# A change to a kernel

A Trainium2 kernel in raw Bass. Each change is traced through the code before it is run; then its result is given, and at the end why.

## The inputs

From the reference program:

~~~python
kernel_name = 'mk_metaformer_d1_conv_nchw384_r2_755444'
~~~

The reference program's inputs, by name, type and shape:

~~~text
x: float32 [16, 192, 32, 32]
L0_conv_weight: float32 [192, 1, 7, 7]
L0_ffn_W1: float32 [768, 192]
L0_ffn_b1: float32 [768]
L0_ffn_W2: float32 [192, 768]
L0_ffn_b2: float32 [192]
~~~

## The kernel

This version passes the check below. Parts that the changes do not touch are left out, as marked.

~~~python
import concourse.bass as bass
from concourse import mybir
from contextlib import ExitStack
F32 = mybir.dt.float32
F16 = mybir.dt.float16
ALU = mybir.AluOpType
ACT = mybir.ActivationFunctionType
AX = mybir.AxisListType
RMAX = bass.bass_isa.ReduceOp.max
P = 128
B, C, H, W = 16, 192, 32, 32
PIX = H * W
HID = 4 * C
KS, PAD = 7, 3
GROUPS = 5
C1 = C - P
HALF = PIX // 2
QTR = HALF // 2
RB = 4
NB = H // RB
NN = B * NB
PAIRS = B // 2
SG = 16
NSG = C // SG
BLK = NN * SG
CG, CU = 4, 2
NCG, NCU = C // CG, C // CU
UW = 64
WW = 3 * CU * P
XSC = 16.0
QB, QEPS = 128.0, 1e-5
CLIP = 127.99999237060547
MT = HID // P
MH = MT // 2
RP1 = HID // GROUPS // 3
RP2 = C // GROUPS
FT = (B // GROUPS * GROUPS) * 2
GT = FT // GROUPS
OW = HALF + QTR
WTN = (3 * HID + MT * C) // 2
PREP = 14
ARENA = 52544
YR, Y2R = 9, 8
YC = 3
KEPT = 4
LAGA = GT
LAGH = LAGA + 1
LAG2 = LAGH + 1
LAGE = LAG2 + 1
LAGF = LAGE + GT
MH = MT // 2
VBLK = {k: (0, 1, 2, 3, 8, 9, 10) if k < PAIRS - 2 else tuple(range(9)) for k in range(PAIRS)}
BATCH = ((0, 2), (2, 6), (6, 10), (10, 12), (12, 15))
BSTEP = (-2, -1, 0, 1, 2)
FREED = {3: 2, 4: 3, 5: 3, 6: 4, 7: 5, 8: 5}
FIRST = 12
BUFS = [u % 4 if u < FIRST else (4, 5, 0, 1, 2, 3)[(u - FIRST) % 6] for u in range(NCU)]
def build(nc, x, cw, w1, b1, w2, b2, out):
    ctx = ExitStack()
    with ctx:
        arena = ctx.enter_context(nc.sbuf_tensor("arena", [P, ARENA], F32))
        def view(at, words, dt=F32):
            v = arena[:, at:at + words]
            return v if dt == F32 else v.bitcast(dt)
        def sb(name, shape, dt=F32):
            return ctx.enter_context(nc.sbuf_tensor(name, shape, dt))
        def sem(name):
            return ctx.enter_context(nc.semaphore(name))
        kz_d = nc.dram_tensor("kz_d", (RB, NCU, 3 * CU * UW * RB), F32).ap()
        park_d = nc.dram_tensor("park_d", (2 * (B - KEPT), P, RB * C), F32).ap()
        X1 = view(0, NN * C).rearrange("p (n c) -> p n c", n=NN)
        XB = NN * C
        XN = view(XB, C * NN).rearrange("p (c n) -> p c n", c=C)
        R = XB + C * NN
        PW = 3 * PIX
        nat = [view(at, PW).rearrange("p (s n) -> p s n", s=3) for at in (XB - 2 * NB * C, R)]
        KZ = view(5 * 2 * NB * C, 6144)[0:C // 2].rearrange("p (r d s u t) -> p r d s u t", r=RB, d=3, s=2, u=UW)
        wb_at = [R + i * WW for i in range(4)] + [XB, XB + WW]
        WB = [view(at, WW).rearrange("p (d c m) -> p d c m", d=3, c=CU) for at in wb_at]
        at = XB + 2 * WW
        WT = view(at, WTN)
        W1A, W1M, W1Q = [WT[:, i * HID // 2:(i + 1) * HID // 2].bitcast(F16) for i in range(3)]
        W2T = WT[:, 3 * HID // 2:WTN].bitcast(F16).rearrange("p (m c) -> p m c", m=MT)
        at += WTN
        w1w = view(at, GROUPS * 3 * C).rearrange("p (g n) -> p g n", g=GROUPS)
        at += GROUPS * 3 * C
# ... lines 87 to 90 left out
        TT = view(XB, 2 * 3 * HALF // 2, F16).rearrange("p (r k n) -> p r k n", r=2, k=3)
        assert 3 * HALF <= 2 * WW
        at = XB + 2 * WW + WTN
        TN = view(at, 2 * RB * C).rearrange("p (r j c) -> p r j c", r=2, j=RB)
        at += 2 * RB * C
        Y2 = view(at, Y2R * OW).rearrange("p (r n) -> p r n", r=Y2R)
# ... lines 97 to 99 left out
        XL = [view(at + i * C * RB, C * RB).rearrange("p (n c) -> p n c", n=RB) for i in range(3)]
        at += 3 * C * RB
        XF = [view(at + i * C * RB, C * RB).rearrange("p (n c) -> p n c", n=RB) for i in range(2)]
        at += 2 * C * RB
        HI = view(at, MT * HALF, F16).rearrange("p (r m n) -> p r m n", r=2, m=MT)
        SA = view(at, NN * 6).rearrange("p (n k) -> p n k", n=NN)
        assert at >= XB + 7 * BLK and at + NN * 6 <= XB + 8 * BLK
        at += MT * HALF
        YB = at
        at = ARENA - 2 * P - P // 2
        assert YB + YC * MT * HALF <= at and R + PW <= at and R + 4 * WW <= at
        perm, ones, ident = view(at, P), view(at + P, P), view(at + 2 * P, P // 2, F16)
        KK = 2 * KS * KS
# ... lines 113 to 116 left out
        b2s = sb("b2s", [P, 2])
        eps = sb("eps", [P, 2])
        ST = sb("ST", [P, 2 * NB, 6])
        DF = sb("DF", [P, 2 * NB])
        SM = sb("SM", [P, NN])
        VR = sb("VR", [P, NN])
# ... lines 123 to 126 left out
        gm = sb("gm", [P, 10])
        bank = [ctx.enter_context(nc.psum_tensor(f"bank{i}", [P, 512], F32)) for i in range(8)]
# ... lines 129 to 131 left out
        t2 = [bank[2 + m // 3][:, (m % 3) * 96:(m % 3) * 96 + 95].bitcast(F16).rearrange("p (g q) -> p g q", g=GROUPS)
              for m in range(MT)]
        m1p = bank[0:2]
        m2a, m2b = bank[2], bank[3]
        tA, tB = bank[4], bank[5]
        xA, xB = bank[6], bank[7]
        consts = sem("consts"); zeroed = sem("zeroed"); ld_k = sem("ld_k"); ker_step = sem("ker_step")
        st_ker = sem("st_ker")
        ld_x = [sem(f"ld_x{i}") for i in range(2)]
        tr1 = sem("tr1"); ev_x = sem("ev_x")
# ... lines 142 to 144 left out
        ld_wb = [sem(f"ld_wb{i}") for i in range(6)]
# ... lines 146 to 150 left out
        tnv = sem("tnv"); trP = sem("trP"); trQ = sem("trQ"); thi = sem("thi"); tlo = sem("tlo")
        mm1 = sem("mm1"); ev1 = sem("ev1"); amx = sem("amx")
        gmx = sem("gmx"); gall = sem("gall"); gsc_t = sem("gsc_t"); gsc = sem("gsc")
        gelu = sem("gelu"); hiA = sem("hiA"); hiV = sem("hiV"); lo2 = sem("lo2")
        mm2 = [sem("mm2a"), sem("mm2b")]; ev2 = sem("ev2"); amx2 = sem("amx2")
        gmx2 = sem("gmx2"); gall2 = sem("gall2"); gsc2_t = sem("gsc2_t"); gsc2 = sem("gsc2")
        xps = sem("xps"); clipd = sem("clipd"); fin = sem("fin"); f15 = sem("f15")
        st_o = [sem(f"st_o{i}") for i in range(Y2R)]; st_f15 = sem("st_f15")
        block = ctx.enter_context(nc.Block())
        def x1half(h, parked):
            return X1[:, RB * h:RB * h + RB, :] if parked is None or h < 2 * KEPT else parked
        def by_rows(o):
            return o.rearrange("p (r w) -> p w r", r=RB)[:, ::-1, :]
        def yslot(u):
            r = u % YR
            at = YB + r * MT * HALF if r < YC else KEPT * NB * C + (r - YC) * MT * HALF
            return view(at, MT * HALF).rearrange("p (g n) -> p g n", n=QTR)
        def low_half(u, m0, m1):
            y = yslot(u)[:, 2 * m0:2 * m1, :].bitcast(F16)
            return y.rearrange("p g (n e) -> p g n e", e=2)[:, :, :, 0]
        def hib(u, m0, m1):
            return HI[:, u % 2, m0:m1, :].rearrange("p m (h n) -> p (m h) n", n=QTR)
        def conv_out_parts(g):
            return X1[:, :, g * CG:(g + 1) * CG], cps[g % 4][:, :].rearrange("p (c n) -> p n c", c=CG)
        def uses(u):
            return BUFS[:u + 1].count(BUFS[u])
        def user_before(u):
            return max((k for k in range(u) if BUFS[k] == BUFS[u]), default=-1)
        def mean1(k):
            return SM[:, 2 * NB * (k % 3):2 * NB * (k % 3 + 1)]
        def var1(k):
            return VR[:, 2 * NB * (k % 3):2 * NB * (k % 3 + 1)]
        def kz_rows(r):
            return [(max(0, r + 1 - RB * d), min(RB, r + 1 + KS - RB * d)) for d in range(3)]
        KZ_USED = [(1 if r == RB - 1 else 0, 2 if r == 0 else 3) for r in range(RB)]
        KER_STEPS = 7 + 2 * sum(z > a for r in range(RB) for a, z in kz_rows(r)) + 1
        def batch_of(i):
            return next(k for k, (a, z) in enumerate(BATCH) if a <= i < z)
        def taken(i):
            return batch_of(i) + 1
        @block.sync
        def _(sp):
            sp.dma_start(kraw, cw.rearrange("(p s) o a b -> p (s o) a b", s=2)).then_inc(ld_k, 16)
            def load_x(k):
                t = nat[k % 2]
                sp.dma_start(t[:, 0:2, :], x[2 * k:2 * k + 2, 0:P, :].rearrange("b c n -> c b n")).then_inc(ld_x[k % 2], 16)
                for e in range(2):
                    sp.dma_start(t[e * C1:(e + 1) * C1, 2, :], x[2 * k + e, P:C, :]).then_inc(ld_x[k % 2], 16)
            load_x(0)
            load_x(1)
            for k in range(2, PAIRS):
                sp.wait_ge(tr1, NB * (k - 1))
                load_x(k)
                if k == 3:
                    sp.wait_ge(ker_step, KER_STEPS)
                    for r, (d0, d1) in enumerate(KZ_USED):
                        sp.dma_start(kz_d[r, :, d0 * CU * UW * RB:d1 * CU * UW * RB],
                                     KZ[:, r, d0:d1, :, :, :].rearrange("p d s u t -> p (d s u t)")).then_inc(st_ker, 16)
            def load_bands(u):
                for r in range(RB):
                    d0, d1 = KZ_USED[r]
                    win = CU * UW * RB
                    src = bass.AP(kz_d.tensor, ((r * NCU + u) * 3 + d0) * win,
                                  [[RB, W], [UW * RB, CU * (d1 - d0)], [1, P]])
                    dst = WB[BUFS[u]][r * W:(r + 1) * W, d0:d1, :, :].rearrange("p d c m -> p (d c) m")
                    sp.dma_start(dst, src).then_inc(ld_wb[BUFS[u]], 16)
            sp.wait_ge(st_ker, 16 * RB)
            sp.wait_ge(tr1, NB * PAIRS)
            for u in range(NCU):
                if u >= 4:
                    sp.wait_ge(conv, 8 if BUFS[u] >= 4 and user_before(u) < 0 else user_before(u) + 1)
                load_bands(u)
            for e in range(2):
                sp.wait_ge(cev[e], NCG // 2)
            for k in range(KEPT // 2, PAIRS):
                a = 4 * (k - KEPT // 2)
                sp.dma_start(park_d[a:a + 4].rearrange("h p m -> p h m"), X1[:, 2 * NB * k:2 * NB * (k + 1), :]
                             .rearrange("p (h n) c -> p h (n c)", h=4)).then_inc(st_pk[k], 16)
            def bring_on(h):
                sp.dma_start(XL[h % 3].rearrange("p n c -> p (n c)"), park_d[h - 2 * KEPT]).then_inc(ld_l[h % 3], 16)
            def bring_back(h):
                sp.dma_start(XF[h % 2].rearrange("p n c -> p (n c)"), park_d[h - 2 * KEPT]).then_inc(ld_f[h % 2], 16)
            def store(u, slot, done):
                b, half = u // 2, u % 2
                sp.dma_start(out[b, 0:P, half * HALF:(half + 1) * HALF], Y2[:, slot, 0:HALF]).then_inc(done, 16)
                for e in range(2):
                    at = half * HALF + e * QTR
                    sp.dma_start(out[b, P:C, at:at + QTR], Y2[e * C1:(e + 1) * C1, slot, HALF:OW]).then_inc(done, 16)
# ... lines 239 to 263 left out
        def _(pool):
            def diagonal(m):
                pool.affine_select(out=m, in_=m, compare_op=ALU.not_equal, fill=1.0, base=0,
                                   pattern=[[-1, P]], channel_multiplier=1).then_inc(consts, 1)
            pool.memset(identf[:, :], 0.0).then_inc(consts, 1)
            pool.wait_ge(consts, 1)
            diagonal(identf[:, :])
            pool.memset(eps[:, 0:1], 1e-6).then_inc(consts, 1)
            pool.memset(eps[:, 1:2], 1e-5 / (XSC * XSC)).then_inc(consts, 1)
            pool.memset(view(5 * 2 * NB * C, 6144), 0.0).then_inc(zeroed, 1)
            pool.memset(ident, 0.0).then_inc(consts, 1)
            pool.wait_ge(consts, 5)
            diagonal(ident)
            pool.memset(ones, 1.0).then_inc(consts, 1)
            pool.tensor_scalar(perm.rearrange("p (w r) -> p r w", r=RB)[:, :, ::-1],
                               identf[:, :].rearrange("p (r w) -> p r w", r=RB), 1.0, None, ALU.mult).then_inc(consts, 1)
            def blanks(at, n, before):
                bufs = view(at, n * WW).rearrange("p (b d m) -> p b d m", b=n, d=3)
                pool.memset(bufs[0:W, :, 2, :], 0.0).then_inc(blank, 1)
                pool.wait_ge(blank, before + 1)
                pool.memset(bufs[P - W:P, :, 0, :], 0.0).then_inc(blank, 1)
            pool.wait_ge(tr1, NB * PAIRS)
            pool.wait_ge(consts, 8)
            blanks(R, 4, 0)
            pool.wait_ge(conv, 8)
            pool.wait_ge(blank, 2)
            blanks(XB, 2, 2)
            pool.wait_ge(blank, 4)
            for s in range(FT + LAGF):
                if 1 <= s <= FT and s % GT == 0:
                    g = s // GT - 1
                    pool.wait_ge(gmx, g + 1)
                    pool.partition_all_reduce(gm[:, 1:2], gm[:, 0:1], P, RMAX).then_inc(gall, 1)
                u = s - LAGH
                if 0 <= u < FT:
                    for e, done in enumerate((hiA, hiV)):
                        pool.wait_ge(done, u + 1)
                        pool.tensor_tensor(out=low_half(u, e * MH, (e + 1) * MH), in0=yslot(u)[:, e * MT:(e + 1) * MT, :],
                                           in1=hib(u, e * MH, (e + 1) * MH), op=ALU.subtract).then_inc(lo2, 1)
                u = s - LAGE
                if 0 <= u < FT and u % GT == GT - 1:
                    pool.wait_ge(gmx2, u // GT + 1)
                    pool.partition_all_reduce(gm[:, 7:8], gm[:, 6:7], P, RMAX).then_inc(gall2, 1)
        @block.scalar
        def _(act):
            act.dma_start(b1s[:, :], b1.rearrange("(m p) -> p m", p=P), allow_slow_non_contiguous=True).then_inc(ld_b, 16)
            act.dma_start(b2s[:, 0:1], b2[0:P].rearrange("(p o) -> p o", o=1)).then_inc(ld_b, 16)
            for e in range(2):
                act.dma_start(b2s[e * C1:(e + 1) * C1, 1:2], b2[P:C].rearrange("(p o) -> p o", o=1)).then_inc(ld_b, 16)
            act.wait_ge(consts, 4)
            def bring(k):
# ... lines 315 to 326 left out
            def deviation(k):
                act.wait_ge(var, k + 1)
                v = var1(k)
                act.activation(v, v, ACT.Sqrt, bias=eps[:, 0:1], scale=1.0 / C).then_inc(sd, 1)
            def normal1(k):
                act.wait_ge(nm, k + 1)
                for n in range(2 * NB):
                    if n not in VBLK[k]:
                        b = 2 * NB * k + n
                        last = act.activation(XN[:, :, b], X1[:, b, :], ACT.Identity, bias=mean1(k)[:, n:n + 1],
                                              scale=var1(k)[:, n:n + 1])
                last.then_inc(xnA, 1)
# ... lines 339 to 345 left out
            def conv_out(g):
                act.wait_ge(conv, 2 * (g + 1))
                dst, src = conv_out_parts(g)
                act.activation(dst, src, ACT.Copy).then_inc(cev[0], 1)
            def sign(dst, src, mean):
                act.activation(dst, src, ACT.Sign, bias=mean, scale=1.0).then_inc(prep_sign, 1)
            for g in range(0, NCG, 2):
                conv_out(g)
                if g == 24:
                    for q in range(GROUPS):
                        act.dma_start(w1w[0:RP1, q, :], w1[q * 3 * RP1:(q + 1) * 3 * RP1, :]
                                      .rearrange("(p r) c -> p (r c)", r=3)).then_inc(ld_w, 16)
                        act.dma_start(w2w[0:RP2, q, :], w2[q * RP2:(q + 1) * RP2, :]).then_inc(ld_w, 16)
                if g == 38:
                    act.wait_ge(prep_mean, 2)
# ... lines 361 to 366 left out
            def x_alone(h):
                act.wait_ge(xps, h + 1)
                act.activation(Y2[:, Y2R - 2 + h, 0:HALF], xA[:, :], ACT.Copy).then_inc(f15, 1)
                act.activation(Y2[:, Y2R - 2 + h, HALF:OW], xB[:, 0:QTR], ACT.Copy).then_inc(f15, 1)
            def deviation2(k):
                a, z = BATCH[k]
                cols = slice(a * NB, z * NB)
                act.wait_ge(var, PAIRS + k + 1)
                act.activation(VR[:, cols], VR[:, cols], ACT.Sqrt, bias=eps[:, 1:2],
                               scale=1.0 / (C * XSC * XSC)).then_inc(sd, 1)
            def token_high(h):
                if h >= 2:
                    act.wait_ge(mm1, MT * (h - 1))
                act.wait_ge(trP, h + 1)
                act.activation(TT[:, h % 2, 0, :], tA[:, :], ACT.Copy).then_inc(thi, 1)
                act.wait_ge(trQ, h + 1)
                act.activation(TT[:, h % 2, 1, :], tB[:, :], ACT.Copy).then_inc(thi, 1)
            def hidden(s, m):
                c = s * MT + m
                act.wait_ge(mm1, c + 1)
                if m == 0:
                    if s >= YR:
                        act.wait_ge(mm2[1], s - YR + 1)
                    elif s >= YC:
                        act.wait_ge(st_pk[KEPT // 2 + s - YC], 16)
                        act.wait_ge(f15, 4)
                        act.wait_ge(var, PAIRS + FREED[s])
                act.activation(yslot(s)[:, 2 * m:2 * m + 2, :], m1p[c % 2][:, :].rearrange("p (h n) -> p h n", h=2),
                               ACT.Identity, bias=b1s[:, m:m + 1], scale=1.0).then_inc(ev1, 1)
            def gelus(u, part):
                act.wait_ge(gsc, u // GT + 1)
                y = yslot(u)[:, 4 * part:4 * part + 4, :]
                act.activation(y, y, ACT.Gelu, scale=gm[:, 5:6]).then_inc(gelu, 1)
            def high(u):
                act.wait_ge(gelu, 3 * (u + 1))
                if u >= 2:
                    act.wait_ge(mm2[1], u - 1)
                act.activation(hib(u, 0, MH), yslot(u)[:, 0:MT, :], ACT.Copy).then_inc(hiA, 1)
            def result(u):
                if u >= Y2R:
                    act.wait_ge(st_o[u % Y2R], 48 * (u // Y2R))
                elif u >= Y2R - 2:
                    act.wait_ge(st_f15, 48 * (u - Y2R + 3))
                act.wait_ge(mm2[0], u + 1)
                act.activation(Y2[:, u % Y2R, 0:HALF], m2a[:, :], ACT.Identity, bias=b2s[:, 0:1], scale=1.0).then_inc(ev2, 1)
                act.wait_ge(mm2[1], u + 1)
                act.activation(Y2[:, u % Y2R, HALF:OW], m2b[:, 0:QTR], ACT.Identity, bias=b2s[:, 1:2], scale=1.0).then_inc(ev2, 1)
            for s in range(-2, FT + LAGF):
                if s == -2:
                    x_alone(0)
                    x_alone(1)
                if s == -2:
                    deviation2(0)
                u, first = s - LAGA, (s - LAGA) % GT == 0
                if 0 <= s - LAGH < FT:
                    high(s - LAGH)
                if 0 <= s - LAGE < FT:
                    result(s - LAGE)
                for m in range(MT):
                    if 0 <= s < FT:
                        hidden(s, m)
                    if m == 1 and 0 <= s + 1 < FT:
                        token_high(s + 1)
                    if m % 2 and 0 <= u < FT and not first:
                        gelus(u, m // 2)
                    for k in range(1, len(BATCH)):
                        if BSTEP[k] + 1 == s and m == 3:
                            deviation2(k)
                if 0 <= u < FT and first:
                    for part in range(3):
                        gelus(u, part)
        @block.vector
        def _(dve):
            v = nc.vector
            dve.wait_ge(ld_k, 16)
            rev = slice(None, None, -1)
            def rot(s, k):
                w = kraw[:, s, :, :]
                if k == 1:
                    return w[:, :, rev].rearrange("p a b -> p b a")
                if k == 2:
                    return w[:, rev, rev]
                return w[:, rev, :].rearrange("p a b -> p b a")
# ... lines 450 to 467 left out
            MIX = 15
            def have(kk):
                k = max(0, kk - PAIRS)
                return min(kk, PAIRS) * 2 * NB + sum(q - p for p, q in BATCH[:k]) * NB
# ... lines 472 to 481 left out
            def stats1(k):
                dve.wait_ge(ev_x, NB * (k + 1))
                if k >= 3:
                    dve.wait_ge(xnA, k - 2)
                    dve.wait_ge(xnV, k - 2)
                for n in range(2 * NB):
                    v.bn_stats(ST[:, n, :], X1[:, 2 * NB * k + n, :]).then_inc(bn, 1)
                merge(k, ST[:, 0:2 * NB, :], DF[:, 0:2 * NB], mean1(k), var1(k))
# ... lines 490 to 505 left out
            def weight_sums():
                dve.wait_ge(ld_w, 32 * GROUPS)
                v.reduce_sum(wsum[0:RP1, 0:GROUPS], w1w[0:RP1, :, :], axis=AX.X).then_inc(prep_sum, 1)
                v.reduce_sum(wsum[0:RP2, GROUPS:], w2w[0:RP2, :, :], axis=AX.X).then_inc(prep_sum, 1)
# ... lines 510 to 517 left out
            def weight_copies(part):
                dve.wait_ge(prep_t, part + 1)
                n = GROUPS * 3 * RP1
                if part == 0:
                    for dst in (W1A, W1M, W1Q):
                        v.memset(dst[:, n:], 0.0).then_inc(prep_done, 1)
                    for dst, src, ch in ((W1A, t1a, slice(0, P)), (W1Q, t1b, slice(0, P)), (W1M, t1a, slice(0, C1)),
                                         (W1M, t1b, slice(C1, P))):
                        o = dst[ch, 0:n].rearrange("p (g q r) -> p g r q", g=GROUPS, r=3)
                        i = src[ch, :].rearrange("p (g r q) -> p g r q", g=GROUPS, r=3)[:, :, :, 0:RP1]
                        v.tensor_copy(o, i).then_inc(prep_done, 1)
                else:
                    v.memset(W2T[:, :, GROUPS * RP2:], 0.0).then_inc(prep_done, 1)
                    for m in range(MT):
                        v.tensor_copy(W2T[:, m, 0:GROUPS * RP2].rearrange("p (g q) -> p g q", g=GROUPS),
                                      t2[m]).then_inc(prep_done, 1)
            def lower_statistics(a, z):
                for n in range(a, z):
                    v.bn_stats(SA[:, n, :], X1[:, n, 0:P]).then_inc(bnA, 1)
            per = NN // 8
            for g in range(NCG):
                if g % 2:
                    dve.wait_ge(conv, 2 * (g + 1))
                    dst, src = conv_out_parts(g)
                    v.tensor_copy(dst, src).then_inc(cev[1], 1)
                if g == 32:
                    for e in range(2):
# ... lines 545 to 590 left out
            def scales(k):
                a, z = BATCH[k]
                cols = slice(a * NB, z * NB)
                dve.wait_ge(sd, PAIRS + k + 1)
                v.reciprocal(VR[:, cols], VR[:, cols]).then_inc(rs, 1)
                dve.wait_ge(rs, PAIRS + k + 1)
                v.tensor_tensor(out=SM[:, cols], in0=SM[:, cols], in1=VR[:, cols], op=ALU.mult).then_inc(nm, 1)
            def normal(h):
                i, half = h // 2, h % 2
                dve.wait_ge(nm, PAIRS + taken(i))
                if i >= KEPT:
                    dve.wait_ge(ld_l[h % 3], 16 * ((h - 2 * KEPT) // 3 + 1))
                if h >= 2:
                    dve.wait_ge(trQ, h - 1)
                x1 = x1half(h, XL[h % 3])
                for jj in range(RB):
                    n = RB * h + jj
                    last = v.tensor_scalar(TN[:, h % 2, jj, :], x1[:, jj, :], VR[:, n:n + 1], SM[:, n:n + 1], ALU.mult, ALU.add)
                last.then_inc(tnv, 1)
            def token_low(h):
                t = TT[:, h % 2, :, :]
                dve.wait_ge(thi, 2 * h + 2)
                v.tensor_tensor(out=t[:, 2, :], in0=tB[:, :], in1=t[:, 1, :], op=ALU.subtract).then_inc(tlo, 1)
                dve.wait_ge(tlo, 2 * h + 1)
                v.tensor_tensor(out=t[0:C1, 1, :], in0=tA[0:C1, :], in1=t[0:C1, 0, :], op=ALU.subtract).then_inc(tlo, 1)
            def high(u):
                dve.wait_ge(gelu, 3 * (u + 1))
                if u >= 2:
                    dve.wait_ge(mm2[1], u - 1)
                v.tensor_copy(hib(u, MH, MT), yslot(u)[:, MT:2 * MT, :]).then_inc(hiV, 1)
            def largest(u):
                dve.wait_ge(ev1, MT * (u + 1))
                v.tensor_reduce(am[:, u % GT:u % GT + 1], yslot(u), AX.XY, ALU.max, apply_absolute_value=True).then_inc(amx, 1)
                if u % GT == GT - 1:
                    g = u // GT + 1
                    dve.wait_ge(amx, u + 1)
                    v.tensor_reduce(gm[:, 0:1], am[:, :], AX.X, ALU.max).then_inc(gmx, 1)
                    dve.wait_ge(gall, g)
                    v.tensor_scalar(gm[:, 2:3], gm[:, 1:2], 1.0 / XSC, QEPS, ALU.mult, ALU.add).then_inc(gsc_t, 1)
                    v.reciprocal(gm[:, 3:4], gm[:, 1:2]).then_inc(gsc_t, 1)
                    dve.wait_ge(gsc_t, 4 * g - 2)
                    v.reciprocal(gm[:, 2:3], gm[:, 2:3]).then_inc(gsc_t, 1)
                    dve.wait_ge(gsc_t, 4 * g - 1)
                    v.tensor_scalar(gm[:, 4:5], gm[:, 2:3], QB / XSC, None, ALU.mult).then_inc(gsc_t, 1)
                    dve.wait_ge(gsc_t, 4 * g)
                    if g >= 2:
                        dve.wait_ge(gelu, 3 * GT * (g - 1))
                    v.tensor_scalar(gm[:, 5:6], gm[:, 3:4], CLIP, gm[:, 4:5], ALU.mult, ALU.min).then_inc(gsc, 1)
            def largest2(u):
                dve.wait_ge(ev2, 2 * (u + 1))
                v.tensor_reduce(am2[:, u % GT:u % GT + 1], Y2[:, u % Y2R, :], AX.X, ALU.max,
                                apply_absolute_value=True).then_inc(amx2, 1)
                if u % GT == GT - 1:
                    dve.wait_ge(amx2, u + 1)
                    v.tensor_reduce(gm[:, 6:7], am2[:, :], AX.X, ALU.max).then_inc(gmx2, 1)
            def final(u):
                if u % GT == 0:
                    g = u // GT + 1
                    dve.wait_ge(gall2, g)
                    v.tensor_scalar(gm[:, 8:9], gm[:, 7:8], QEPS, None, ALU.add).then_inc(gsc2_t, 1)
                    dve.wait_ge(gsc2_t, 2 * g - 1)
                    v.reciprocal(gm[:, 8:9], gm[:, 8:9]).then_inc(gsc2_t, 1)
                    dve.wait_ge(gsc2_t, 2 * g)
                    v.tensor_scalar(gm[:, 9:10], gm[:, 8:9], QB, None, ALU.mult).then_inc(gsc2, 1)
                    dve.wait_ge(gsc2, g)
                y = Y2[:, u % Y2R, :]
                v.tensor_scalar(y, y, gm[:, 9:10], CLIP, ALU.mult, ALU.min).then_inc(clipd, 1)
                dve.wait_ge(xps, 2 + u + 1)
                dve.wait_ge(clipd, u + 1)
                v.scalar_tensor_tensor(out=y[:, 0:HALF], in0=y[:, 0:HALF], scalar=-CLIP, in1=xA[:, :], op0=ALU.max, op1=ALU.add)
                v.scalar_tensor_tensor(out=y[:, HALF:OW], in0=y[:, HALF:OW], scalar=-CLIP, in1=xB[:, 0:QTR],
                                       op0=ALU.max, op1=ALU.add).then_inc(fin, 1)
            for e in range(2):
                dve.wait_ge(cev[e], NCG // 2)
            for s in range(-2, FT + LAGF):
                for k in range(1, len(BATCH)):
                    if BSTEP[k] + 2 == s:
                        scales(k)
                if 0 <= s + 1 < FT:
                    token_low(s + 1)
                if 0 <= s - LAGH < FT:
                    high(s - LAGH)
                if s >= -1 and s + 2 < FT:
                    normal(s + 2)
                if 1 <= s <= FT:
                    largest(s - 1)
                for k in range(len(BATCH)):
                    if BSTEP[k] == s:
                        statistics(k)
                if s == -2:
                    scales(0)
                    normal(0)
                if s == -1:
                    weight_copies(1)
                if 0 <= s - LAGF < FT:
                    final(s - LAGF)
                if 0 <= s - LAGE < FT:
                    largest2(s - LAGE)
        @block.tensor
        def _(pe):
            t = nc.tensor
            pe.wait_ge(consts, 2)
            for k in range(PAIRS):
                pe.wait_ge(ld_x[k % 2], 48 * (k // 2 + 1))
                for j in range(NB):
                    n = NB * k + j
                    if n >= 8:
                        pe.wait_ge(ev_x, n - 7)
                    o = bank[n % 8][:, 0:2 * C].rearrange("p (b c) -> p b c", b=2)
                    cols = slice(j * P, (j + 1) * P)
# ... lines 701 to 741 left out
            def x_back(h, parked):
                x1 = x1half(h, parked)
                for jj in range(RB):
                    t.transpose(by_rows(xA[:, jj * P:(jj + 1) * P]), x1[:, jj, 0:P], identf[:, :])
                for jj in range(2):
                    t.transpose(by_rows(xB[:, jj * P:(jj + 1) * P]), x1[:, 2 + jj, C1:C], identf[:, :])
                for jj in range(2):
                    last = t.transpose(by_rows(xB[0:C1, jj * P:(jj + 1) * P]), x1[:, jj, P:C], identf[:, :])
                last.then_inc(xps, 1)
            def tokens(h):
                pe.wait_ge(tnv, h + 1)
                if h >= 1:
                    pe.wait_ge(tlo, 2 * h)
                for jj in range(RB):
                    last = t.transpose(by_rows(tA[:, jj * P:(jj + 1) * P]), TN[:, h % 2, jj, 0:P], identf[:, :])
                last.then_inc(trP, 1)
                for jj in range(RB):
                    last = t.transpose(by_rows(tB[:, jj * P:(jj + 1) * P]), TN[:, h % 2, jj, C1:C], identf[:, :])
                last.then_inc(trQ, 1)
            def hidden(s, m):
                c = s * MT + m
                if m == 0:
                    pe.wait_ge(tlo, 2 * s + 2)
                if c >= 2:
                    pe.wait_ge(ev1, c - 1)
                o = m1p[c % 2][:, :]
                fs = slice(m * P, (m + 1) * P)
                t.matmul(o, W1A[:, fs], TT[:, s % 2, 0, :], start=True, stop=False)
                t.matmul(o, W1M[:, fs], TT[:, s % 2, 1, :], start=False, stop=False)
                t.matmul(o, W1Q[:, fs], TT[:, s % 2, 2, :], start=False, stop=True).then_inc(mm1, 1)
            def lower(u, m):
                if m == 0 and u >= 1:
                    pe.wait_ge(ev2, 2 * u)
                if m % MH == 0:
                    pe.wait_ge(lo2, 2 * u + m // MH + 1)
                o = m2a[:, :].rearrange("p (h n) -> p h n", h=2)
                for n, src in enumerate((hib(u, m, m + 1), low_half(u, m, m + 1))):
                    last = t.matmul(o, W2T[:, m, 0:P], src, start=(m == n == 0), stop=(m == MT - 1 and n == 1))
                if m == MT - 1:
                    last.then_inc(mm2[0], 1)
            def upper(u):
                for m in range(MT):
                    for n, src in enumerate((hib(u, m, m + 1), low_half(u, m, m + 1))):
                        for e in range(2):
                            last = t.matmul(m2b[e * C1:(e + 1) * C1, 0:QTR], W2T[:, m, P:C], src[:, e, :],
                                            start=(m == n == 0), stop=(m == MT - 1 and n == 1))
                last.then_inc(mm2[1], 1)
            for e in range(2):
                pe.wait_ge(cev[e], NCG // 2)
            for s in range(-2, FT + LAGF):
                if s == -2:
                    pe.wait_ge(prep_sign, 2 * GROUPS)
                    for m in range(MT):
                        for q in range(GROUPS):
                            last = t.transpose(t2[m][:, q, :], w2s[q][0:RP2, m, :], ident[0:RP2, 0:RP2])
                    last.then_inc(prep_t, 1)
                    for half in range(2):
                        if half:
                            pe.wait_ge(f15, 2)
                        x_back(FT + half, None)
                    continue
                u = s - LAGF
                if 0 <= u < FT:
                    pe.wait_ge(f15, 4)
                    if u:
                        pe.wait_ge(fin, u)
                    if u >= 2 * KEPT:
                        pe.wait_ge(ld_f[u % 2], 16 * ((u - 2 * KEPT) // 2 + 1))
                    x_back(u, XF[u % 2])
                if 0 <= s + 1 < FT:
                    tokens(s + 1)
                if s == 0:
                    pe.wait_ge(prep_done, PREP)
                    pe.wait_ge(bias_step, 1)
                u = s - LAG2
                for m in range(MT):
                    if 0 <= s < FT:
                        hidden(s, m)
                    if 0 <= u < FT:
                        lower(u, m)
                if 0 <= u < FT:
                    upper(u)
def kernel(x, L0_conv_weight, L0_ffn_W1, L0_ffn_b1, L0_ffn_W2, L0_ffn_b2):
    import numpy as np
    import concourse.bacc as bacc
    from concourse.bass_utils import run_bass_kernel_spmd
    nc = bacc.Bacc("TRN2", target_bir_lowering=False, num_devices=1)
    arrays, args = {}, []
    for name, a in (("x", np.asarray(x).reshape(B, C, PIX)), ("cw", L0_conv_weight), ("w1", L0_ffn_W1),
                    ("b1", L0_ffn_b1), ("w2", L0_ffn_W2), ("b2", L0_ffn_b2)):
        a = np.ascontiguousarray(a)
        arrays[name] = a
        args.append(nc.dram_tensor(name, a.shape, mybir.dt.from_np(a.dtype), kind="ExternalInput").ap())
    out = nc.dram_tensor("out", (B, C, PIX), F32, kind="ExternalOutput").ap()
    build(nc, *args, out)
    r = run_bass_kernel_spmd(nc, [arrays], core_ids=[0])
    return r.results[0]["out"].reshape(B, C, H, W)
~~~

## The check

Each version is built for the chip and then run in the instruction-level simulator with its race detector on. The run must end, and the outputs must be finite and agree with the reference within bounds. A version can fail by a data race, a semaphore race, a deadlock, NaN or inf, wrong values, a read of memory that it has not written, or a refusal by the build. The simulator fills memory that was never written with NaN and refuses most reads of bytes that still belong to an earlier tile. The race detector takes semaphore waits and drains, with what follows from them, as order. Queue order serves between TensorE's matmuls and transposes, except in the row-tile case below; on another engine it does not order a compute instruction's write after an earlier compute instruction's read, whatever the distance. It also counts as data races, when nothing orders them, two engines on one PSUM bank and 32-partition quadrant, reads included; two matmuls from different row tiles of one tiling mode into one bank and quadrant; and two Pool instructions in which different Q7 cores both read or both write the same 16 partitions, the cores being counted from each operand's start partition. A wait on an engine's compute instruction covers its earlier compute instructions. Most reads of SBUF or PSUM bytes last written under another tensor's name are refused, padding included.

## Change 1, to the kernel above

~~~diff
--- before.py
+++ after.py
@@ -31,14 +31,13 @@
 QB, QEPS = 128.0, 1e-5
 CLIP = 127.99999237060547
 MT = HID // P
-MH = MT // 2
 RP1 = HID // GROUPS // 3
 RP2 = C // GROUPS
 FT = (B // GROUPS * GROUPS) * 2
 GT = FT // GROUPS
 OW = HALF + QTR
-WTN = (3 * HID + MT * C) // 2
-PREP = 14
+WTN = (3 * HID + MT * C) // 2 + C
+PREP = 15
 ARENA = 52544
 YR, Y2R = 9, 8
 YC = 3
@@ -48,7 +47,7 @@
 LAG2 = LAGH + 1
 LAGE = LAG2 + 1
 LAGF = LAGE + GT
-MH = MT // 2
+MF = 1
 VBLK = {k: (0, 1, 2, 3, 8, 9, 10) if k < PAIRS - 2 else tuple(range(9)) for k in range(PAIRS)}
 BATCH = ((0, 2), (2, 6), (6, 10), (10, 12), (12, 15))
 BSTEP = (-2, -1, 0, 1, 2)
@@ -80,7 +79,8 @@
         at = XB + 2 * WW
         WT = view(at, WTN)
         W1A, W1M, W1Q = [WT[:, i * HID // 2:(i + 1) * HID // 2].bitcast(F16) for i in range(3)]
-        W2T = WT[:, 3 * HID // 2:WTN].bitcast(F16).rearrange("p (m c) -> p m c", m=MT)
+        W2T = WT[:, 3 * HID // 2:WTN - C].bitcast(F16).rearrange("p (m c) -> p m c", m=MT)
+        W2F = WT[:, WTN - C:WTN]
         at += WTN
         w1w = view(at, GROUPS * 3 * C).rearrange("p (g n) -> p g n", g=GROUPS)
         at += GROUPS * 3 * C
@@ -101,10 +101,10 @@
         at += 3 * C * RB
         XF = [view(at + i * C * RB, C * RB).rearrange("p (n c) -> p n c", n=RB) for i in range(2)]
         at += 2 * C * RB
-        HI = view(at, MT * HALF, F16).rearrange("p (r m n) -> p r m n", r=2, m=MT)
+        HI = view(at, (MT - MF) * HALF, F16).rearrange("p (r m n) -> p r m n", r=2, m=MT - MF)
         SA = view(at, NN * 6).rearrange("p (n k) -> p n k", n=NN)
-        assert at >= XB + 7 * BLK and at + NN * 6 <= XB + 8 * BLK
-        at += MT * HALF
+        assert at + NN * 6 <= XB + 8 * BLK and at >= XB + 4 * BLK
+        at += (MT - MF) * HALF
         YB = at
         at = ARENA - 2 * P - P // 2
         assert YB + YC * MT * HALF <= at and R + PW <= at and R + 4 * WW <= at
@@ -151,10 +151,10 @@
         tnv = sem("tnv"); trP = sem("trP"); trQ = sem("trQ"); thi = sem("thi"); tlo = sem("tlo")
         mm1 = sem("mm1"); ev1 = sem("ev1"); amx = sem("amx")
         gmx = sem("gmx"); gall = sem("gall"); gsc_t = sem("gsc_t"); gsc = sem("gsc")
-        gelu = sem("gelu"); hiA = sem("hiA"); hiV = sem("hiV"); lo2 = sem("lo2")
+        gelu = sem("gelu"); hi2 = sem("hi2"); lo2 = sem("lo2")
         mm2 = [sem("mm2a"), sem("mm2b")]; ev2 = sem("ev2"); amx2 = sem("amx2")
         gmx2 = sem("gmx2"); gall2 = sem("gall2"); gsc2_t = sem("gsc2_t"); gsc2 = sem("gsc2")
-        xps = sem("xps"); clipd = sem("clipd"); fin = sem("fin"); f15 = sem("f15")
+        xps = sem("xps"); fin = sem("fin"); f15 = sem("f15")
         st_o = [sem(f"st_o{i}") for i in range(Y2R)]; st_f15 = sem("st_f15")
         block = ctx.enter_context(nc.Block())
         def x1half(h, parked):
@@ -169,7 +169,7 @@
             y = yslot(u)[:, 2 * m0:2 * m1, :].bitcast(F16)
             return y.rearrange("p g (n e) -> p g n e", e=2)[:, :, :, 0]
         def hib(u, m0, m1):
-            return HI[:, u % 2, m0:m1, :].rearrange("p m (h n) -> p (m h) n", n=QTR)
+            return HI[:, u % 2, m0 - MF:m1 - MF, :].rearrange("p m (h n) -> p (m h) n", n=QTR)
         def conv_out_parts(g):
             return X1[:, :, g * CG:(g + 1) * CG], cps[g % 4][:, :].rearrange("p (c n) -> p n c", c=CG)
         def uses(u):
@@ -188,6 +188,14 @@
             return next(k for k, (a, z) in enumerate(BATCH) if a <= i < z)
         def taken(i):
             return batch_of(i) + 1
+        def load_bands(q, u, rows):
+            for r in rows:
+                d0, d1 = (1 if r == RB - 1 else 0), (2 if r == 0 else 3)
+                win = CU * UW * RB
+                src = bass.AP(kz_d.tensor, ((r * NCU + u) * 3 + d0) * win,
+                              [[RB, W], [UW * RB, CU * (d1 - d0)], [1, P]])
+                dst = WB[BUFS[u]][r * W:(r + 1) * W, d0:d1, :, :].rearrange("p d c m -> p (d c) m")
+                q.dma_start(dst, src).then_inc(ld_wb[BUFS[u]], 16)
         @block.sync
         def _(sp):
             sp.dma_start(kraw, cw.rearrange("(p s) o a b -> p (s o) a b", s=2)).then_inc(ld_k, 16)
@@ -206,20 +214,12 @@
                     for r, (d0, d1) in enumerate(KZ_USED):
                         sp.dma_start(kz_d[r, :, d0 * CU * UW * RB:d1 * CU * UW * RB],
                                      KZ[:, r, d0:d1, :, :, :].rearrange("p d s u t -> p (d s u t)")).then_inc(st_ker, 16)
-            def load_bands(u):
-                for r in range(RB):
-                    d0, d1 = KZ_USED[r]
-                    win = CU * UW * RB
-                    src = bass.AP(kz_d.tensor, ((r * NCU + u) * 3 + d0) * win,
-                                  [[RB, W], [UW * RB, CU * (d1 - d0)], [1, P]])
-                    dst = WB[BUFS[u]][r * W:(r + 1) * W, d0:d1, :, :].rearrange("p d c m -> p (d c) m")
-                    sp.dma_start(dst, src).then_inc(ld_wb[BUFS[u]], 16)
             sp.wait_ge(st_ker, 16 * RB)
             sp.wait_ge(tr1, NB * PAIRS)
             for u in range(NCU):
                 if u >= 4:
                     sp.wait_ge(conv, 8 if BUFS[u] >= 4 and user_before(u) < 0 else user_before(u) + 1)
-                load_bands(u)
+                load_bands(sp, u, (0, 1))
             for e in range(2):
                 sp.wait_ge(cev[e], NCG // 2)
             for k in range(KEPT // 2, PAIRS):
@@ -294,12 +294,6 @@
                     g = s // GT - 1
                     pool.wait_ge(gmx, g + 1)
                     pool.partition_all_reduce(gm[:, 1:2], gm[:, 0:1], P, RMAX).then_inc(gall, 1)
-                u = s - LAGH
-                if 0 <= u < FT:
-                    for e, done in enumerate((hiA, hiV)):
-                        pool.wait_ge(done, u + 1)
-                        pool.tensor_tensor(out=low_half(u, e * MH, (e + 1) * MH), in0=yslot(u)[:, e * MT:(e + 1) * MT, :],
-                                           in1=hib(u, e * MH, (e + 1) * MH), op=ALU.subtract).then_inc(lo2, 1)
                 u = s - LAGE
                 if 0 <= u < FT and u % GT == GT - 1:
                     pool.wait_ge(gmx2, u // GT + 1)
@@ -349,8 +343,17 @@
                 act.activation(dst, src, ACT.Copy).then_inc(cev[0], 1)
             def sign(dst, src, mean):
                 act.activation(dst, src, ACT.Sign, bias=mean, scale=1.0).then_inc(prep_sign, 1)
+            act.wait_ge(st_ker, 16 * RB)
+            act.wait_ge(tr1, NB * PAIRS)
+            for u in range(4):
+                load_bands(act, u, (2, 3))
+            loaded = 4
             for g in range(0, NCG, 2):
                 conv_out(g)
+                while loaded < NCU and (8 if BUFS[loaded] >= 4 and user_before(loaded) < 0 else user_before(loaded) + 1) \
+                        <= 2 * (g + 1):
+                    load_bands(act, loaded, (2, 3))
+                    loaded += 1
                 if g == 24:
                     for q in range(GROUPS):
                         act.dma_start(w1w[0:RP1, q, :], w1[q * 3 * RP1:(q + 1) * 3 * RP1, :]
@@ -397,44 +400,47 @@
                 act.wait_ge(gsc, u // GT + 1)
                 y = yslot(u)[:, 4 * part:4 * part + 4, :]
                 act.activation(y, y, ACT.Gelu, scale=gm[:, 5:6]).then_inc(gelu, 1)
-            def high(u):
-                act.wait_ge(gelu, 3 * (u + 1))
-                if u >= 2:
+            def high(u, part):
+                if part == 0 and u >= 2:
                     act.wait_ge(mm2[1], u - 1)
-                act.activation(hib(u, 0, MH), yslot(u)[:, 0:MT, :], ACT.Copy).then_inc(hiA, 1)
-            def result(u):
-                if u >= Y2R:
-                    act.wait_ge(st_o[u % Y2R], 48 * (u // Y2R))
-                elif u >= Y2R - 2:
-                    act.wait_ge(st_f15, 48 * (u - Y2R + 3))
-                act.wait_ge(mm2[0], u + 1)
-                act.activation(Y2[:, u % Y2R, 0:HALF], m2a[:, :], ACT.Identity, bias=b2s[:, 0:1], scale=1.0).then_inc(ev2, 1)
-                act.wait_ge(mm2[1], u + 1)
-                act.activation(Y2[:, u % Y2R, HALF:OW], m2b[:, 0:QTR], ACT.Identity, bias=b2s[:, 1:2], scale=1.0).then_inc(ev2, 1)
+                act.wait_ge(gelu, 3 * u + part + 1)
+                m0, m1 = max(MF, 2 * part), 2 * part + 2
+                act.activation(hib(u, m0, m1), yslot(u)[:, 2 * m0:2 * m1, :], ACT.Copy).then_inc(hi2, 1)
+            def result(u, part):
+                if part == 0:
+                    if u >= Y2R:
+                        act.wait_ge(st_o[u % Y2R], 48 * (u // Y2R))
+                    elif u >= Y2R - 2:
+                        act.wait_ge(st_f15, 48 * (u - Y2R + 3))
+                    act.wait_ge(mm2[0], u + 1)
+                    act.activation(Y2[:, u % Y2R, 0:HALF], m2a[:, :], ACT.Identity, bias=b2s[:, 0:1], scale=1.0).then_inc(ev2, 1)
+                else:
+                    act.wait_ge(mm2[1], u + 1)
+                    act.activation(Y2[:, u % Y2R, HALF:OW], m2b[:, 0:QTR], ACT.Identity, bias=b2s[:, 1:2], scale=1.0) \
+                        .then_inc(ev2, 1)
             for s in range(-2, FT + LAGF):
                 if s == -2:
                     x_alone(0)
                     x_alone(1)
                 if s == -2:
                     deviation2(0)
-                u, first = s - LAGA, (s - LAGA) % GT == 0
-                if 0 <= s - LAGH < FT:
-                    high(s - LAGH)
-                if 0 <= s - LAGE < FT:
-                    result(s - LAGE)
+                u, k, w = s - LAGA, s - LAGH, s - LAGE
                 for m in range(MT):
                     if 0 <= s < FT:
                         hidden(s, m)
-                    if m == 1 and 0 <= s + 1 < FT:
+                    if m in (0, 1, 3) and 0 <= k < FT:
+                        high(k, min(m, 2))
+                    if m < 2 and 0 <= w < FT:
+                        result(w, m)
+                    if m == 2 and 0 <= s + 1 < FT:
                         token_high(s + 1)
-                    if m % 2 and 0 <= u < FT and not first:
-                        gelus(u, m // 2)
-                    for k in range(1, len(BATCH)):
-                        if BSTEP[k] + 1 == s and m == 3:
-                            deviation2(k)
-                if 0 <= u < FT and first:
-                    for part in range(3):
-                        gelus(u, part)
+                    if m >= 4 and 0 <= u < FT:
+                        gelus(u, m - 4)
+                    for b in range(1, len(BATCH)):
+                        if BSTEP[b] + 1 == s and m == 3:
+                            deviation2(b)
+                if 0 <= u < FT:
+                    gelus(u, 2)
         @block.vector
         def _(dve):
             v = nc.vector
@@ -528,7 +534,11 @@
                         v.tensor_copy(o, i).then_inc(prep_done, 1)
                 else:
                     v.memset(W2T[:, :, GROUPS * RP2:], 0.0).then_inc(prep_done, 1)
-                    for m in range(MT):
+                    v.memset(W2F[:, GROUPS * RP2:], 0.0).then_inc(prep_done, 1)
+                    for m in range(MF):
+                        v.tensor_copy(W2F[:, 0:GROUPS * RP2].rearrange("p (g q) -> p g q", g=GROUPS),
+                                      t2[m]).then_inc(prep_done, 1)
+                    for m in range(MF, MT):
                         v.tensor_copy(W2T[:, m, 0:GROUPS * RP2].rearrange("p (g q) -> p g q", g=GROUPS),
                                       t2[m]).then_inc(prep_done, 1)
             def lower_statistics(a, z):
@@ -613,11 +623,11 @@
                 v.tensor_tensor(out=t[:, 2, :], in0=tB[:, :], in1=t[:, 1, :], op=ALU.subtract).then_inc(tlo, 1)
                 dve.wait_ge(tlo, 2 * h + 1)
                 v.tensor_tensor(out=t[0:C1, 1, :], in0=tA[0:C1, :], in1=t[0:C1, 0, :], op=ALU.subtract).then_inc(tlo, 1)
-            def high(u):
-                dve.wait_ge(gelu, 3 * (u + 1))
-                if u >= 2:
-                    dve.wait_ge(mm2[1], u - 1)
-                v.tensor_copy(hib(u, MH, MT), yslot(u)[:, MT:2 * MT, :]).then_inc(hiV, 1)
+            def low(u, part):
+                dve.wait_ge(hi2, 3 * u + (2 if part == 0 else 3))
+                m0, m1 = (MF, MT // 2) if part == 0 else (MT // 2, MT)
+                v.tensor_tensor(out=low_half(u, m0, m1), in0=yslot(u)[:, 2 * m0:2 * m1, :], in1=hib(u, m0, m1),
+                                op=ALU.subtract).then_inc(lo2, 1)
             def largest(u):
                 dve.wait_ge(ev1, MT * (u + 1))
                 v.tensor_reduce(am[:, u % GT:u % GT + 1], yslot(u), AX.XY, ALU.max, apply_absolute_value=True).then_inc(amx, 1)
@@ -648,32 +658,38 @@
                     g = u // GT + 1
                     dve.wait_ge(gall2, g)
                     v.tensor_scalar(gm[:, 8:9], gm[:, 7:8], QEPS, None, ALU.add).then_inc(gsc2_t, 1)
-                    dve.wait_ge(gsc2_t, 2 * g - 1)
+                    v.reciprocal(gm[:, 2:3], gm[:, 7:8]).then_inc(gsc2_t, 1)
+                    dve.wait_ge(gsc2_t, 4 * g - 3)
                     v.reciprocal(gm[:, 8:9], gm[:, 8:9]).then_inc(gsc2_t, 1)
-                    dve.wait_ge(gsc2_t, 2 * g)
-                    v.tensor_scalar(gm[:, 9:10], gm[:, 8:9], QB, None, ALU.mult).then_inc(gsc2, 1)
+                    dve.wait_ge(gsc2_t, 4 * g - 1)
+                    v.tensor_scalar(gm[:, 8:9], gm[:, 8:9], QB, None, ALU.mult).then_inc(gsc2_t, 1)
+                    dve.wait_ge(gsc2_t, 4 * g)
+                    v.tensor_scalar(gm[:, 9:10], gm[:, 2:3], CLIP, gm[:, 8:9], ALU.mult, ALU.min).then_inc(gsc2, 1)
                     dve.wait_ge(gsc2, g)
                 y = Y2[:, u % Y2R, :]
-                v.tensor_scalar(y, y, gm[:, 9:10], CLIP, ALU.mult, ALU.min).then_inc(clipd, 1)
                 dve.wait_ge(xps, 2 + u + 1)
-                dve.wait_ge(clipd, u + 1)
-                v.scalar_tensor_tensor(out=y[:, 0:HALF], in0=y[:, 0:HALF], scalar=-CLIP, in1=xA[:, :], op0=ALU.max, op1=ALU.add)
-                v.scalar_tensor_tensor(out=y[:, HALF:OW], in0=y[:, HALF:OW], scalar=-CLIP, in1=xB[:, 0:QTR],
-                                       op0=ALU.max, op1=ALU.add).then_inc(fin, 1)
+                v.scalar_tensor_tensor(out=y[:, 0:HALF], in0=y[:, 0:HALF], scalar=gm[:, 9:10], in1=xA[:, :], op0=ALU.mult, op1=ALU.add)
+                v.scalar_tensor_tensor(out=y[:, HALF:OW], in0=y[:, HALF:OW], scalar=gm[:, 9:10], in1=xB[:, 0:QTR],
+                                       op0=ALU.mult, op1=ALU.add).then_inc(fin, 1)
             for e in range(2):
                 dve.wait_ge(cev[e], NCG // 2)
             for s in range(-2, FT + LAGF):
                 for k in range(1, len(BATCH)):
                     if BSTEP[k] + 2 == s:
                         scales(k)
+                first = s % GT == 0
+                if first and 1 <= s <= FT:
+                    largest(s - 1)
+                if 0 <= s - LAGF < FT:
+                    final(s - LAGF)
+                if not first and 1 <= s <= FT:
+                    largest(s - 1)
+                if 0 <= s - LAGH < FT:
+                    low(s - LAGH, 0)
                 if 0 <= s + 1 < FT:
                     token_low(s + 1)
-                if 0 <= s - LAGH < FT:
-                    high(s - LAGH)
                 if s >= -1 and s + 2 < FT:
                     normal(s + 2)
-                if 1 <= s <= FT:
-                    largest(s - 1)
                 for k in range(len(BATCH)):
                     if BSTEP[k] == s:
                         statistics(k)
@@ -682,8 +698,8 @@
                     normal(0)
                 if s == -1:
                     weight_copies(1)
-                if 0 <= s - LAGF < FT:
-                    final(s - LAGF)
+                if 0 <= s - LAGH < FT:
+                    low(s - LAGH, 1)
                 if 0 <= s - LAGE < FT:
                     largest2(s - LAGE)
         @block.tensor
@@ -769,21 +785,29 @@
                 t.matmul(o, W1A[:, fs], TT[:, s % 2, 0, :], start=True, stop=False)
                 t.matmul(o, W1M[:, fs], TT[:, s % 2, 1, :], start=False, stop=False)
                 t.matmul(o, W1Q[:, fs], TT[:, s % 2, 2, :], start=False, stop=True).then_inc(mm1, 1)
+            def products(u, m):
+                if m < MF:
+                    return ((W2F, yslot(u)[:, 2 * m:2 * m + 2, :]),)
+                return ((W2T[:, m, :], hib(u, m, m + 1)), (W2T[:, m, :], low_half(u, m, m + 1)))
             def lower(u, m):
-                if m == 0 and u >= 1:
-                    pe.wait_ge(ev2, 2 * u)
-                if m % MH == 0:
-                    pe.wait_ge(lo2, 2 * u + m // MH + 1)
+                if m == 0:
+                    pe.wait_ge(gelu, 3 * u + 1)
+                    if u >= 1:
+                        pe.wait_ge(ev2, 2 * u)
+                if m == MF:
+                    pe.wait_ge(lo2, 2 * u + 1)
+                if m == MT // 2:
+                    pe.wait_ge(lo2, 2 * u + 2)
                 o = m2a[:, :].rearrange("p (h n) -> p h n", h=2)
-                for n, src in enumerate((hib(u, m, m + 1), low_half(u, m, m + 1))):
-                    last = t.matmul(o, W2T[:, m, 0:P], src, start=(m == n == 0), stop=(m == MT - 1 and n == 1))
+                for n, (wt, src) in enumerate(products(u, m)):
+                    last = t.matmul(o, wt[:, 0:P], src, start=(m == n == 0), stop=(m == MT - 1 and n == 1))
                 if m == MT - 1:
                     last.then_inc(mm2[0], 1)
             def upper(u):
                 for m in range(MT):
-                    for n, src in enumerate((hib(u, m, m + 1), low_half(u, m, m + 1))):
+                    for n, (wt, src) in enumerate(products(u, m)):
                         for e in range(2):
-                            last = t.matmul(m2b[e * C1:(e + 1) * C1, 0:QTR], W2T[:, m, P:C], src[:, e, :],
+                            last = t.matmul(m2b[e * C1:(e + 1) * C1, 0:QTR], wt[:, P:C], src[:, e, :],
                                             start=(m == n == 0), stop=(m == MT - 1 and n == 1))
                 last.then_inc(mm2[1], 1)
             for e in range(2):
@@ -800,25 +824,26 @@
                             pe.wait_ge(f15, 2)
                         x_back(FT + half, None)
                     continue
-                u = s - LAGF
-                if 0 <= u < FT:
-                    pe.wait_ge(f15, 4)
-                    if u:
-                        pe.wait_ge(fin, u)
-                    if u >= 2 * KEPT:
-                        pe.wait_ge(ld_f[u % 2], 16 * ((u - 2 * KEPT) // 2 + 1))
-                    x_back(u, XF[u % 2])
-                if 0 <= s + 1 < FT:
-                    tokens(s + 1)
+                v, u = s + 1 - LAGF, s - LAG2
+                if s == -1:
+                    tokens(0)
                 if s == 0:
                     pe.wait_ge(prep_done, PREP)
                     pe.wait_ge(bias_step, 1)
-                u = s - LAG2
                 for m in range(MT):
                     if 0 <= s < FT:
                         hidden(s, m)
                     if 0 <= u < FT:
                         lower(u, m)
+                    if m == 1 and 0 <= s < FT - 1:
+                        tokens(s + 1)
+                    if m == 3 and 0 <= v < FT:
+                        pe.wait_ge(f15, 4)
+                        if v:
+                            pe.wait_ge(fin, v)
+                        if v >= 2 * KEPT:
+                            pe.wait_ge(ld_f[v % 2], 16 * ((v - 2 * KEPT) // 2 + 1))
+                        x_back(v, XF[v % 2])
                 if 0 <= u < FT:
                     upper(u)
 def kernel(x, L0_conv_weight, L0_ffn_W1, L0_ffn_b1, L0_ffn_W2, L0_ffn_b2):
~~~

### Trace

**Step 1. The diff, hunk by hunk.**
- Constants: one `MH` goes, the other becomes `MF = 1`. `WTN` grows by C = 192 words and `PREP` becomes 15.
- Views: `W2F` is an fp32 weight block at the tail of `WT`. `HI` shrinks to MT-MF = 5 blocks, and the SA assert is relaxed.
- Semaphores: `hiA`, `hiV` and `clipd` go; `hi2` comes.
- `hib` is indexed by `m0 - MF`.
- `load_bands` becomes shared: SP loads rows 0,1 and ACT loads rows 2,3 into `WB`, with `ld_wb`.
- Pool: the low-half subtraction is removed.
- ACT: `high` has three parts, `result` is split over m = 0 and 1, `token_high` moves to m == 2, and the gelus move.
- DVE: `W2F` copies are added; `low` replaces `high`; `final` uses `gm[:,2:3]` and `gm[:,9:10]` without clipping; the step order changes.
- PE: `products` is added, `lower` gets new waits, and `tokens` and `x_back` move inside the m loop.

**Step 2. Constants and space.** MT = 6, FT = 30, GT = 6, so LAGA = 6, LAGH = 7, LAG2 = 8, LAGE = 9, LAGF = 15. WTN = 1728 + 192 = 1920. From the printed lines, SA starts at XB + 1536 + 1920 + 1536 + 6144 + 2304 + 1536 = XB + 14976 and ends at XB + 15744, under XB + 16384. The left-out lines 97 to 99 may add to this and are not guessed. Does YB overflow? `HI` loses 512 words and `WT` gains 192, so YB moves down by 320. That closes the space question.

**Step 3. `W2F` and `PREP`.** Who writes `W2F` before PE reads it? `weight_copies(1)` writes columns 0:190 from `t2[0]` and a memset writes 190:192. The increments are 3 + 4 in part 0 and 1 + 1 + 1 + 5 = 8 in part 1, which makes 15 = PREP, and PE waits `prep_done, PREP` at s = 0. `W2T[:, 0, :]` is no longer copied, but `products` reads `W2F` for m = 0. Both operands of that product are fp32, and PSUM accumulates fp32. Nothing is open here.

**Step 4. Split band loads.** Can ACT starve PE in the convolution? ACT loads u = 0..3 first. After `conv_out(0)` (conv >= 2) it loads u = 4,5, and after g = 2 (conv >= 6) it loads u = 6..9. At g = 4 the wait is conv >= 10, which needs u up to 9: loaded. Then u = 10..15 go out, and g = 6 needs conv 14, covered by u up to 13. Each load follows a conv count that retires the buffer's previous user. The memset blanks (rows 0:32 at d = 2, rows 96:128 at d = 0) miss the loaded windows. The convolution progresses as far as the printed lines show; `conv_group` is left out.

**Step 5. DVE `final`.** `gsc2_t` counts four per group: add, reciprocal of `gm[:,7:8]`, reciprocal of `gm[:,8:9]`, multiply. The waits 4g-3, 4g-1 and 4g match. Does the reuse of `gm[:,2:3]` collide with `largest`? `largest` waits `gsc_t, 4*g` after its read of that column, and `final` ends its own use with `gsc2, g`. Rewriting `gm[:,9:10]` follows a wait on a later DVE instruction, which covers the earlier STT reads. Scaling by min(CLIP/max, QB/(max+eps)) keeps magnitudes within about CLIP, so dropping the clip is numerically harmless.

**Step 6. `low` against `high`.** ACT's three `high` parts increment `hi2` to 3u+3; `low(u,0)` waits for 3u+2 (blocks 1..3) and reads blocks 1,2, and `low(u,1)` waits for 3u+3. DVE overwrites the slot's low halves only after that ACT read has completed. The removed DVE wait on `mm2[1]` survives in ACT's `high(u,0)`, which guards the `HI` ring.

**Step 7. Does the new ACT order still feed PE in the steady loop?** PE's step is `for m in range(MT): hidden(s, m)` followed by `lower(u, m)`, with u = s - 8. At m = 0, `lower` executes `pe.wait_ge(ev2, 2 * u)` when u >= 1.

`ev2` is incremented only in `result`: once by part 0 and once by part 1. On ACT, w = s - 9 = u - 1, and the loop body for each m is `hidden(s, m)`, then `high`, then `result(w, m)` for m < 2.

**Step 8. First trips.** At s = 8, u = 0: no `ev2` wait, and w = -1, so there is no result. PE finishes `lower(0,·)` and `upper(0)`, which gives `mm2[0]` = `mm2[1]` = 1.

At s = 9, u = 1, w = 0:
- PE issues `hidden(9,0)`, c = 54, raising `mm1` to 55. It then enters `lower(1,0)`: gelu >= 4 is met by ACT's earlier steps, and then it waits for ev2 >= 2.
- ACT runs `hidden(9,0)` (mm1 >= 55), `high(2,0)`, and `result(0,0)`, so ev2 = 1.
- ACT goes to m = 1 and calls `hidden(9,1)`, which does `act.wait_ge(mm1, c + 1)` with c = 55, that is, mm1 >= 56.
- mm1 = 56 comes only from PE's `hidden(9,1)`, which stands after `lower(1,0)` in PE's stream.
- `result(0,1)`, which would make ev2 = 2, stands after `hidden(9,1)` on ACT.

**Step 9. Can anything break the cycle?** Does another path raise `ev2`? No: `result` is its only writer. Could PE run `hidden(9,1)` past the wait? The Trainium skill's TensorE page says matmuls stay in program order and only weight loads are pulled ahead; the wait sits in PE's own stream. In the old code ACT called the whole `result(s - LAGE)` before the m loop, so ev2 reached 2u without PE's next `hidden`. The split removed that. s = 9 lies below FT = 30, so `hidden` is live on both engines.

**Step 10. Remaining places.** `x_back(v)` first runs at s = 14, and `tokens(s+1)` after m = 1 precedes ACT's `token_high` at m = 2, which is consistent. Neither changes the stop at s = 9.

**Step 11. Weighing.** The cycle PE `lower(1,0)` → ev2 = 2 → ACT `result(0,1)` → ACT `hidden(9,1)` → mm1 = 56 → PE `hidden(9,1)` → behind `lower(1,0)` holds on every schedule. No earlier race, bad read or space fault was found in the printed lines. The forecast is that the run stops in token step 9 with PE and ACT waiting on each other.

Verdict before the run: it deadlocks (chance of passing: 3 in 100).

### Result

The version deadlocked.

~~~text
DeadlockException: Deadlock detected!
simulate(): machine quiescent with 35 timeline(s) still parked — deadlock:
  core 0 I-1358: parked on SemWait { wait: SyncWait { sync_type: semaphore, id: 158, ant_name: Some("mm1"), wait_mode: sem_ge_imm, wait_value: Some(56), wait_reg: None }, receive_overhead_ns: 8 }
  core 0 I-3189: parked on SemWait { wait: SyncWait { sync_type: semaphore, id: 166, ant_name: Some("hi2"), wait_mode: sem_ge_imm, wait_value: Some(8), wait_reg: None }, receive_overhead_ns: 7 }
  core 0 I-408: parked on SemWait { wait: SyncWait { sync_type: semaphore, id: 153, ant_name: Some("tnv"), wait_mode: sem_ge_imm, wait_value: Some(12), wait_reg: None }, receive_overhead_ns: 0 }
  core 0 I-5293: parked on SemWait { wait: SyncWait { sync_type: semaphore, id: 170, ant_name: Some("ev2"), wait_mode: sem_ge_imm, wait_value: Some(2), wait_reg: None }, receive_overhead_ns: 29 }
[cut]
~~~

## Trying a fix

Step 8 found it: `mm1` 56 is ACT's `hidden(9,1)`, `ev2` 2 is PE's `lower(1,0)`, and `hi2` 8 is DVE's `low(2,0)` behind ACT. `lower` overwrites only `m2a`, so count 2u-1 suffices there; 2u belongs before `upper` overwrites `m2b`.

~~~diff
--- before.py
+++ after.py
@@ -794,5 +794,5 @@
                     pe.wait_ge(gelu, 3 * u + 1)
                     if u >= 1:
-                        pe.wait_ge(ev2, 2 * u)
+                        pe.wait_ge(ev2, 2 * u - 1)
                 if m == MF:
                     pe.wait_ge(lo2, 2 * u + 1)
@@ -805,4 +805,6 @@
                     last.then_inc(mm2[0], 1)
             def upper(u):
+                if u >= 1:
+                    pe.wait_ge(ev2, 2 * u)
                 for m in range(MT):
                     for n, (wt, src) in enumerate(products(u, m)):
~~~

At step 9 `result(0,0)` gives `ev2` 1, freeing `lower(1,0)` and then `hidden(9,1)`; `result(0,1)` gives 2 before `upper(1)`. ACT increments in order, so 2u-1 names part 0. Banks 2 and 3 stay guarded and no space changes. The remaining risk is a later fault hidden until now, above all in the left-out SP loop beside the earlier `x_back`; the printed waits show no second cycle. Chance of passing: 83 in 100.

The patched version passed the check.

The pass confirms that the changed waits end the deadlock and that no second fault that this check finds stood behind it; the patched version was not run on a chip. The patch cures the fault: `lower` waits for one count less, `upper` takes the full count, and the change's split work stays. Neither hunk ran alone. Moving `result(w, 1)` ahead of ACT's `hidden(s, 1)` would, by the code, also break the cycle.

## Why change 1 failed

The rule, from the code: a wait whose only increment stands behind the waiter can never be met. Before the change ACT ran the whole `result(s - LAGE)` ahead of the m loop, so both increments came before any wait on that step's matmuls. A chip would hang too; the Trainium skill's page on debugging hangs lists unsatisfiable semaphore waits.

The trace in hindsight. The forecast before the first run was right. Steps 7 and 8 decided it; their numbers recount and match the message. Step 4 is false in one sentence: "Each load follows a conv count that retires the buffer's previous user". Loads u = 0 to 3 follow only `st_ker` and `tr1`, and u = 12 and 13 have `user_before` of -1, so their bound is conv >= 8 with no previous user in `BUFS`. Step 2 left lines 97 to 99 open and still called the space question closed, and step 4 rested in part on the left-out `conv_group`. The deadlock in token step 9 settles that the run gets through the convolution.

To carry over. When a block of work on one engine is split and interleaved into a loop whose iterations wait on another engine, check that every increment the other engine needs before its next iteration stands ahead of the first wait on that next iteration.
